# A change to a kernel

A Trainium2 kernel in raw Bass. Each change is traced through the code before it is run; then its result is given, and at the end why.

## The inputs

The reference program's inputs, by name, type and shape:

~~~text
x: float32 [1250, 1024]
src: int32 [21250]
dst: int32 [21250]
edge_weight: float32 [21250]
L0_gnn_bias: float32 [1024]
L1_gnn_rms_w: float32 [1024]
L1_gnn_W_down: float32 [1024, 256]
L1_gnn_Wl: float32 [256, 256]
L1_gnn_Wr: float32 [256, 256]
L1_gnn_att: float32 [4, 64]
L1_gnn_W_up: float32 [256, 1024]
L2_gnn_W: float32 [1024, 1024]
L2_gnn_b: float32 [1024]
L3_gnn_W_self0: float32 [1024, 1024]
L3_gnn_W_neigh0: float32 [1024, 1024]
L3_gnn_b0: float32 [1024]
L3_gnn_W_self1: float32 [1024, 1024]
L3_gnn_W_neigh1: float32 [1024, 1024]
L3_gnn_b1: float32 [1024]
~~~

## The kernel

This version passes the check below. Parts that the changes do not touch are left out, as marked.

~~~python
from contextlib import ExitStack
import concourse.bass as bass
from concourse import mybir
DT = mybir.dt
F32, F32R, I32 = DT.float32, DT.float32r, DT.int32
ALU = mybir.AluOpType
ACT = mybir.ActivationFunctionType
AX = mybir.AxisListType
P = 128
NODES, EDGES = 1250, 21250
FEAT, HID, HEADS = 1024, 256, 4
HEAD_DIM = HID // HEADS
BLOCKS = -(-NODES // P)
ROWS = BLOCKS * P
KB = FEAT // P
HALF = 512
PART = P // 2
QUAD = HALF // P
PAIR = 2 * P
SUB = 55
SUBS = -(-NODES // SUB)
SUB_TILES = 8
# ... lines 23 to 30 left out
CELL = 11
CELL_VIEW = 2 * P
CELL_COLS = CELL * BLOCKS
BATCH = 4
BATCHES = -(-NODES // (CELL * BATCH))
CELLS = BATCH * BATCHES
WEIGHT_BATCHES = -(-FEAT // (CELL * BATCH))
# ... lines 38 to 40 left out
KH = HID // P
QUADS = SUB_TILES // QUAD
# ... lines 43 to 50 left out
class Memory:
    def __init__(self, nc, ctx, stage):
        self.nc, self.ctx, self.stage, self.named, self.gathered, self.gaps = nc, ctx, stage, [], [], 0
    def sb(self, name, shape, dtype=F32, side=None):
        return self.ctx.enter_context(self.nc.sbuf_tensor(f"{self.stage}_{name}", shape, dtype, side=side))
# ... lines 56 to 61 stand in the diff
        self.named.append(self.ctx.enter_context(self.nc.semaphore(f"{self.stage}_{name}")))
        return self.named[-1]
    def sems(self, name, n=2):
        return [self.sem(f"{name}{i}") for i in range(n)]
# ... lines 66 to 68 left out
    def clear(self):
        numbers = sorted(sem.num for sem in self.named)
        ends = [n for n in numbers if n + 1 not in numbers]
        if self.gathered:
            low = min(sem.num for sem in self.gathered)
            self.nc.gpsimd.dma_reset(range(low, low + len(self.gathered)))
        for first, last in zip([n for n in numbers if n - 1 not in numbers], ends):
# ... lines 76 to 89 left out
def setup(nc, io, g, edge_fields):
    with ExitStack() as ctx:
# ... lines 92 to 96 left out
        row = g["row"]
# ... lines 98 to 109 left out
        ranges_loaded, made, ident_step, ident_made, iota_made = (
            m.sem(n) for n in "ranges_loaded made ident_step ident_made iota_made".split())
        found_ready, found_turned, most_ready, most_turned = (
            m.sem(n) for n in "found_ready found_turned most_ready most_turned".split())
        one_ready, row_made = m.sem("one_ready"), m.sem("row_made")
        block = m.block(gpsimd_works=True)
        @block.sync
        def _(sp):
# ... lines 118 to 120 left out
        def _(pool):
            pool.iota(cell_i[:, :], pattern=[[CELL, CELLS]], base=0, channel_multiplier=0).then_inc(made, 1)
            pool.iota(start_i[:, :], pattern=[[GROUP, ROW_GROUPS]], base=0, channel_multiplier=ROW_EDGES)\
                .then_inc(made, 1)
            pool.iota(row_i[:, :], pattern=[[0, 1]], base=0, channel_multiplier=1).then_inc(made, 1)
# ... lines 126 to 129 left out
            pool.iota(iota_i[:, :], pattern=[[1, ROWS]], base=0, channel_multiplier=0).then_inc(iota_made, 1)
# ... lines 131 to 136 left out
        def _(act):
# ... lines 138 to 147 left out
        def _(dve):
# ... lines 149 to 168 left out
            for n in range(2):
                nc.vector.tensor_reduce(found[n][:, 0:CELLS], cell_hit[:, n], AX.X, ALU.max).then_inc(found_ready, 1)
            dve.wait_ge(iota_made, 1)
            nc.vector.tensor_copy(g["iota"][:, :], iota_i[:, :])
# ... lines 173 to 176 left out
            nc.vector.tensor_scalar(cell_first[:, :], most[0][:, :], -1.0, FAR_EDGE, ALU.mult, ALU.add)
            dve.drain()
            nc.vector.tensor_scalar(cell_first[:, :], cell_first[:, :], float(P * ROW_EDGES - GROUP), None, ALU.min)
            dve.drain()
            nc.vector.tensor_scalar(g["cell_row"][:, :], cell_first[:, :], 1.0 / GROUP, None, ALU.mult)\
# ... lines 182 to 190 stand in the diff
            nc.vector.tensor_scalar(rounds[:, :], rounds[:, :], 1.0 / CELL_VIEW, 0.5 - 0.5 / CELL_VIEW, ALU.mult, ALU.add)
            dve.drain()
# ... lines 193 to 196 left out
        def _(pe):
# ... lines 198 to 204 left out
def gather_fields(nc, g, edge_fields, landed):
    nc.gpsimd.indirect_dma_start(g["fields"][:, :, :].rearrange("g e f -> g (e f)"), None,
                                 edge_fields.rearrange("(r n) f -> r (n f)", n=GROUP),
# ... lines 208 to 236 stand in the diff
        key_made, part_made, fields_turned, weight_turned, weight_kept = (
            m.sem(n) for n in "key_made part_made fields_turned weight_turned weight_kept".split())
        src_ready, key_ready, weighted_ready, counted, cells_done, added, weight_out = (
            m.sem(n) for n in "src_ready key_ready weighted_ready counted cells_done added weight_out".split())
# ... lines 241 to 247 stand in the diff
            nc.gpsimd.tensor_scalar(g["cell_row"][:, :], g["cell_row"][:, :], CELL_VIEW // GROUP, None, ALU.add)\
                .then_inc(row_moved, 1)
            pool.wait_ge(row_moved, 1)
# ... lines 251 to 263 stand in the diff
                if b in weights_at:
                    sp.wait_ge(weight_stored, 16 * b)
                if b < WEIGHT_BATCHES:
                    sp.dma_start(wt_d[b * BATCH * CELL:(b + 1) * BATCH * CELL, :]
                                 .rearrange("(c n) (a s) -> (n a) c s", c=BATCH, s=P),
                                 g["weights_held"][0:CELL_COLS, b, :].rearrange("p (c s) -> p c s", c=BATCH))\
# ... lines 270 to 272 left out
                for j in range(BLOCKS):
                    if whole_at[j] == b + 1:
# ... lines 275 to 292 stand in the diff
            for n, held in enumerate((edge_key, edge_src)):
                nc.vector.tensor_copy(held[:, :, :].rearrange("p g t -> p t g"),
                                      turn_ps[0][:, n * 2 * CELLS:(n + 1) * 2 * CELLS]
                                      .rearrange("p (t g) -> p t g", t=2))
            dve.drain()
            def mark(hot, held, b, width, ready):
                wide = [P, 2 * BATCH, width]
                nc.vector.tensor_tensor(
                    hot[:, :, :], g["iota"][:, 0:width].unsqueeze(1).to_broadcast(wide),
                    held[:, b * BATCH:(b + 1) * BATCH, :].rearrange("p g t -> p (g t)").unsqueeze(2).to_broadcast(wide),
                    ALU.is_equal).then_inc(ready, 1)
            def mark_sources(b):
                if b >= 2:
                    dve.wait_ge(counted, b - 1)
                    dve.wait_ge(weighted_ready, min(b - 1, WEIGHT_BATCHES))
                mark(src_hot[b % 2], edge_src, b, P, src_ready)
            def mark_keys(b):
                if b >= 2:
                    dve.wait_ge(cells_done, b - 1)
                mark(key_hot[b % 2], edge_key, b, CELL_COLS, key_ready)
            def add_counts(b):
                nodes = slice(b * BATCH * CELL, (b + 1) * BATCH * CELL)
                held = g["counts_t"][:, :, nodes]
                dve.wait_ge(counted, b + 1)
                nc.vector.tensor_tensor(held, count_ps[b % 2][:, :].rearrange("p (n a) -> p a n", a=BLOCKS),
                                        held.bitcast(F32), ALU.add).then_inc(added, 1)
            def add_weights(b):
                held = g["weights_held"][0:CELL_COLS, b, :]
                dve.wait_ge(cells_done, b + 1)
                nc.vector.tensor_tensor(held, weight_ps[b % 2][:, :], held, ALU.add).then_inc(weight_out, 1)
            def take_degrees(pair):
                dve.drain()
                dve.wait_ge(degrees_summed, pair + 1)
                for j in range(2):
                    nc.vector.tensor_tensor_reduce(unread[:, j, :], degree_ps[:, pair % 2, j * P:(j + 1) * P],
                                                   g["ident"][:, :], 1.0, 0.0, ALU.mult, ALU.add,
                                                   g["degree"][:, 2 * pair + j:2 * pair + j + 1])\
                        .then_inc(degrees_taken, 1)
            mark_sources(0)
            for b in range(BATCHES):
                mark_keys(b)
                if b + 1 < BATCHES:
                    mark_sources(b + 1)
                if 1 <= b <= WEIGHT_BATCHES:
# ... lines 337 to 348 left out
            dve.sem_inc(rooted, 1)
# ... lines 350 to 355 left out
        def _(act):
# ... lines 357 to 362 left out
            def weigh_hot(b):
                s = b % 2
                act.wait_ge(src_ready, b + 1)
                if b >= 2:
                    act.wait_ge(cells_done, b - 1)
                for t in range(2 * BATCH):
                    last = nc.scalar.activation(src_weight[s][:, t, :], src_hot[s][:, t, :].bitcast(F32), ACT.Copy,
                                                scale=edge_weight[:, b * BATCH + t // 2, t % 2:t % 2 + 1])
# ... lines 371 to 380 stand in the diff
            act.wait_ge(rooted, 1)
            nc.scalar.activation(g["root"][:, :], g["degree"][:, :], ACT.Sqrt, bias=g["one"][:, :])\
                .then_inc(rooted, 1)
        @block.tensor
        def _(pe):
            for n, (held, made) in enumerate(((key, key_made), (part, part_made))):
# ... lines 387 to 392 left out
            for t in range(2):
                nc.tensor.transpose(turn_ps[1][:, t * CELLS:(t + 1) * CELLS], weight[:, t * P:(t + 1) * P],
                                    g["ident"][0:CELLS, 0:CELLS]).then_inc(weight_turned, 1)
            def add_cells(b):
# ... lines 397 to 407 left out
                if b < WEIGHT_BATCHES:
# ... lines 409 to 416 left out
                    last.then_inc(cells_done, 1)
                else:
                    pe.wait_ge(counted, b + 1)
                    pe.sem_inc(cells_done, 1)
            def add_degrees(pair):
                pe.wait_ge(added, pair_at[pair])
                if pair >= 2:
                    pe.wait_ge(degrees_taken, 2 * (pair - 1))
                for a in range(BLOCKS):
                    last = nc.tensor.matmul(degree_ps[:, pair % 2, :], ones[:, :],
# ... lines 427 to 442 stand in the diff
                                     bass.IndirectOffsetOnAxis(src[:, a * QUAD + t:a * QUAD + t + 1], 0))\
            .then_inc(landed, 16)
def picked(g, first, end):
    return g["pick"][:, first:end, :].rearrange("p x n -> p (x n)")
def rows(dram, tile):
    return dram[bass.ds(tile * P, P), :]
class WeightSplit:
    def __init__(self, m, name, dram, width, blocks=KB, scale=None):
# ... lines 451 to 456 left out
        self.raw_free = m.sem(f"{name}_raw_free")
        self.hi_ready = m.sem(f"{name}_hi_ready")
# ... lines 459 to 470 left out
    def low(self, dve, nc):
        for k in range(self.blocks):
            dve.wait_ge(self.hi_ready, k + 1)
            scale = 1.0 if self.scale is None else self.scale[:, k:k + 1]
            nc.vector.scalar_tensor_tensor(out=self.lo[:, k, :], in0=self.raw[:, k % self.slots, :], scalar=scale,
                                           in1=self.hi[:, k, :].bitcast(F32), op0=ALU.mult,
                                           op1=ALU.subtract).then_inc(self.raw_free, 1)
    def wait(self, pe, k):
        pe.wait_ge(self.raw_free, k + 1)
def product(nc, out, hi, lo, split, width=FEAT):
    step = min(width, HALF)
    for k in range(split.blocks):
        split.wait(nc.tensor, k)
# ... lines 484 to 489 left out
class Norm:
    def __init__(self, m):
# ... lines 492 to 494 left out
        self.var_ready, self.std_ready = m.sem("ln_var_ready"), m.sem("ln_std_ready")
# ... lines 496 to 499 left out
    def program(self, dve, nc, out, x, n):
# ... lines 501 to 504 left out
        dve.wait_ge(self.std_ready, n)
        nc.vector.reciprocal(self.rstd[:, :], self.rstd[:, :])
# ... lines 507 to 514 stand in the diff
        m = Memory(nc, ctx, "front")
        rms_w = m.sb("rms_w", [P, KB])
        m.half_line()
        w = WeightSplit(m, "down", io["L1_gnn_W_down"], HID, scale=rms_w)
        left = WeightSplit(m, "left", io["L1_gnn_Wl"], HID, blocks=KH)
        right = WeightSplit(m, "right", io["L1_gnn_Wr"], HID, blocks=KH)
# ... lines 521 to 529 stand in the diff
        rms = m.sb("rms", [P, 2, 2])
        down = m.sb("down", [P, HID])
        xl = m.sb("xl", [P, 2, HID])
        xr = [m.sb(f"xr_{part}", [P, 2, HID], F32R) for part in ("hi", "lo")]
# ... lines 534 to 551 left out
        found = m.sb("found", [P, P])
        most = m.sb("most", [P, 1])
# ... lines 554 to 566 stand in the diff
        s = {n: m.sem(n) for n in names.split()}
        x_ready, xt_ready, y_stored = m.sems("x_ready"), m.sems("xt_ready"), m.sems("y_stored")
        xl_stored, xr_stored = m.sems("xl_stored"), m.sems("xr_stored")
        block = m.block()
        def own_messages(engine, first, end, heads):
            for h in heads:
                own_xl = bass.AP(xl_d.tensor, first * SUB * HID + h * HEAD_DIM,
                                 [[HID, OWN_ROWS], [SUB * HID, end - first], [1, HEAD_DIM]])
                engine.dma_start(summed[0:OWN_ROWS, first:end, h, 0:HEAD_DIM], own_xl).then_inc(g["own_loaded"], 16)
# ... lines 576 to 593 left out
                engine.wait_ge(xr_stored[u], 48 * ((tiles + 1 - u) // 2))
        @block.sync
# ... lines 596 to 603 stand in the diff
                u = tile % 2
                if tile >= 2:
                    sp.wait_ge(s["y_ps_free"], tile - 1)
                sp.dma_start(x[:, u, :], rows(io["x"], tile)).then_inc(x_ready[u], 16)
            def store_normed(tile):
                u = tile % 2
                sp.wait_ge(s["normed"], tile + 1)
                sp.dma_start(rows(x1_d, tile), y[:, u, :]).then_inc(y_stored[u], 16)
            def store_heads(tile):
                u = tile % 2
                sp.wait_ge(s["xl_ready"], tile + 1)
                sp.dma_start(rows(xl_d, tile), xl[:, u, :]).then_inc(xl_stored[u], 16)
                sp.wait_ge(s["xr_lo_ready"], tile + 1)
                for d, part in zip(xr_d, xr):
                    sp.dma_start(rows(d, tile), part[:, u, :].bitcast(F32)).then_inc(xr_stored[u], 16)
                sp.wait_ge(s["xr_whole"], tile + 1)
                if tile < BLOCKS - 1:
# ... lines 621 to 627 stand in the diff
            w.load(sp)
            load_plain(1)
            left.load(sp)
            right.load(sp)
            sp.dma_start(att_row[:, :], io["L1_gnn_att"].partition_broadcast(P)).then_inc(s["att_ready"], 16)
            sp.dma_start(dst_held[:, :, :].rearrange("p g n -> p (g n)"), io["dst_by_row"])\
                .then_inc(s["ranges_loaded"], 16)
            sp.dma_start(att[:, :], io["att_cols"]).then_inc(s["att_loaded"], 16)
# ... lines 636 to 667 left out
        def _(pool):
            pool.iota(node_i[:, :], pattern=[[SUB, SUBS]], base=0, channel_multiplier=1).then_inc(s["counted_up"], 1)
            pool.iota(start_i[:, :], pattern=[[FINE, ROW_FINES]], base=0, channel_multiplier=ROW_EDGES)\
                .then_inc(s["counted_up"], 1)
            pool.iota(sub_i[:, :], pattern=[[SUB, SUBS]], base=0, channel_multiplier=0).then_inc(s["counted_up"], 1)
# ... lines 673 to 676 left out
        def _(pe):
            def multiply(tile, half):
                u = tile % 2
                passes = [(part, k) for part in range(3) for k in range(KB)]
# ... lines 681 to 692 stand in the diff
                                                start=(n == 0), stop=(n == len(passes) - 1))
                if half == 1:
                    last.then_inc(s["multiplied"], 1)
            def turn(tile):
                pe.wait_ge(s["normed"], tile + 1)
# ... lines 698 to 702 left out
                last.then_inc(s["turned"], 1)
# ... lines 704 to 714 left out
            def multiply_down(tile):
                pe.wait_ge(s["dt_lo_ready"], tile + 1)
                pe.wait_ge(s["xr_ready"], tile)
                if tile == CLEAR - 1:
                    pe.wait_ge(s["most_ready"], 1)
                if tile == CLEAR:
# ... lines 721 to 727 stand in the diff
                    pe.wait_ge(s["found_ready"], 1)
                    pe.wait_ge(s["xl_ready"], CLEAR - 1)
# ... lines 730 to 743 left out
                    multiply_turned(tile - 1)
        @block.scalar
# ... lines 746 to 753 stand in the diff
                    .then_inc(s["xt_hi_ready"], 1)
            def square_sum(tile):
                u = tile % 2
                act.wait_ge(s["normed"], tile + 1)
# ... lines 758 to 763 left out
            def take_turned(tile):
                act.wait_ge(s["turned"], tile + 1)
# ... lines 766 to 775 left out
            def take_heads(tile):
# ... lines 777 to 779 left out
                    act.wait_ge(xr_stored[u], 48 * (tile // 2))
                nc.scalar.activation(xr[0][:, u, :], xr_ps[:, :], ACT.Copy).then_inc(s["xr_hi_ready"], 1)
# ... lines 782 to 790 stand in the diff
                if tile < BLOCKS:
                    norm.root(act, nc, g, tile + 1)
                    square_sum(tile)
                if tile == 0:
                    act.wait_ge(s["rms_ready"], 16)
# ... lines 796 to 811 left out
            own_messages(act, EARLY * P // SUB, SUBS, range(HEADS // 2, HEADS))
        @block.vector
# ... lines 814 to 820 stand in the diff
                                        xt_hi[u][:, :, :].bitcast(F32), ALU.subtract).then_inc(s["xt_lo_ready"], 1)
            def add_bias(tile):
                u = tile % 2
                dve.wait_ge(x_ready[u], 16 * (tile // 2 + 1))
                nc.vector.tensor_tensor(x[:, u, :], x[:, u, :], bias[:, :], ALU.add).then_inc(s["bias_added"], 1)
            def finish(tile):
                u = tile % 2
                dve.wait_ge(s["bias_added"], tile + 1)
                if tile >= 2:
                    dve.wait_ge(y_stored[u], 16 * (tile // 2))
# ... lines 831 to 837 stand in the diff
                u = tile % 2
                dve.wait_ge(s["squared"], tile + 1)
# ... lines 840 to 846 left out
            def take_turned(tile):
                dve.wait_ge(s["yt_hi_ready"], tile + 1)
                nc.vector.tensor_tensor(yt_lo[:, :, :].rearrange("p b n -> p (b n)"), yt_ps[:, :],
                                        yt_hi[:, :, :].rearrange("p b n -> p (b n)").bitcast(F32),
                                        ALU.subtract).then_inc(s["yt_lo_ready"], 1)
            def take_down(tile):
                dve.wait_ge(s["dt_hi_ready"], tile + 1)
                nc.vector.tensor_tensor(dt_lo[:, :, :].rearrange("p b n -> p (b n)"), dt_ps[:, :],
                                        dt_hi[:, :, :].rearrange("p b n -> p (b n)").bitcast(F32),
                                        ALU.subtract).then_inc(s["dt_lo_ready"], 1)
            def take_heads(tile):
# ... lines 858 to 870 left out
                nc.vector.tensor_reduce(loop_score[:, u, :].rearrange("p (t k) -> p k t", t=2),
                                        loop_sum[:, :].rearrange("p (k t d) -> p k t d", k=KH, t=2),
                                        AX.X, ALU.add).then_inc(s["xr_whole"], 1)
            def begin_ranges():
# ... lines 875 to 883 left out
                nc.vector.tensor_scalar(starts[:, 1, :], starts[:, 0, :], float(FINE), None, ALU.add)
                dve.drain()
                nc.vector.tensor_scalar(starts[:, 0, :], starts[:, 0, :], -1.0, FAR_EDGE, ALU.mult, ALU.add)
                dve.drain()
            def number_nodes():
# ... lines 889 to 894 stand in the diff
                nc.vector.tensor_scalar(g["part_sign"][:, 1:2], row[:, :], float(PART), -1.0, ALU.is_ge, ALU.mult)
                dve.drain()
                nc.vector.tensor_scalar(g["node"][:, :], g["node"][:, :], lower[:, :], 1.0, ALU.add, ALU.add)
                nc.vector.tensor_scalar(held_row[:, 0:1], row[:, :], lower[:, :], None, ALU.add)
# ... lines 899 to 907 left out
                    nc.vector.tensor_copy(g["att_rows"][r:r + PART, k, HEADS + h:HEADS + h + 1], att[r:r + PART, k:k + 1])
            def limit_edges():
# ... lines 910 to 924 left out
                nc.vector.tensor_scalar(rounds[:, :], rounds[:, :], 1.0 / WINDOW, 0.5 - 0.5 / WINDOW, ALU.mult, ALU.add)
                dve.drain()
# ... lines 927 to 936 stand in the diff
            for tile in range(BLOCKS + 2):
                if tile < BLOCKS:
# ... lines 939 to 972 left out
                if tile == CLEAR:
                    nc.vector.memset(best[:, :, :], 0.0)
                    nc.vector.memset(summed[:, :, :, :], 1.0).then_inc(s["best_clear"], 1)
def attention_stage(nc, g, src_d, dst_d, xl_d, xr_d, best, summed, x1_d, mixed_d, fetched, first_src, first_got,
# ... lines 977 to 984 left out
    with nc.Fori(0, rounds) as again, ExitStack() as ctx:
        m = Memory(nc, ctx, "attention")
        def slots(name, shape, dtype=F32, n=2):
# ... lines 988 to 1014 left out
        cleared, nothing_made, nothing_stored = (m.sem(n) for n in "cleared nothing_made nothing_stored".split())
        src_ready, dst_ready, xr_ready, raw_ready = (
            m.sems(f"{n}_ready", k) for n, k in (("src", 3), ("dst", 4), ("xr", 3), ("raw", RAWS)))
        w_high_ready, w_low_ready, next_src, next_loaded, ahead_loaded = (
            m.sem(n) for n in "w_high_ready w_low_ready next_src next_loaded ahead_loaded".split())
        wide_ready = m.sems("wide_ready")
        got_ready = m.sems("got_ready", GOT)
        next_got = m.sem("next_got")
        m.gathered = got_ready + [next_got]
        hot_t_ready, message_ready, scaled_ready, bent_ready, scored, rows_ready, far_ready, spread_out, maxed = (
            m.sem(n) for n in
            "hot_t_ready message_ready scaled_ready bent_ready scored rows_ready far_ready spread_out maxed".split())
        fall_ready, shift_ready, shifted, shifted_out, turned, clamp_ready, exp_ready, keep_ready, hot_ready = (
# ... lines 1028 to 1038 left out
        def held(j, a):
# ... lines 1040 to 1051 left out
        def _(sp):
            def load(j):
# ... lines 1054 to 1073 left out
                held = min(PART, 32 * ((ROWS - j * SUB) // 32))
# ... lines 1075 to 1128 left out
        def _(pool):
# ... lines 1130 to 1144 left out
        def _(pe):
# ... lines 1146 to 1168 left out
                nc.tensor.matmul(row_ps[j % 2][:, :], g["att_rows"][:, k, (1 - a) * HEADS:(1 - a) * HEADS + P],
                                 bent[i % 3][:, :], start=(i % UNITS == 0), stop=(i % UNITS == UNITS - 1),
                                 skip_group_check=True).then_inc(scored, 1)
# ... lines 1172 to 1253 left out
        def _(act):
# ... lines 1255 to 1316 left out
        def _(dve):
# ... lines 1318 to 1323 left out
            def take_max(j, u):
                a, k = half_of(u)
                mask = far[j % 3][:, a * HALF:(a + 1) * HALF]
                unread = weighted[j % 2][:, :, :, :].rearrange("p t h d -> p (t h d)")[:, a * HALF:(a + 1) * HALF]
# ... lines 1328 to 1346 left out
            def find_edges(j):
                dve.wait_ge(dst_ready[j % 4], 16 * (j // 4 + 1))
                shape = [P, SUB_TILES, SUB]
                nc.vector.tensor_tensor(hot[j % 2][:, 0:SUB_TILES, :], g["iota"][:, j * SUB:(j + 1) * SUB].unsqueeze(1)
                                        .to_broadcast(shape), dst[j % 4][:, :].unsqueeze(2).to_broadcast(shape),
                                        ALU.is_equal).then_inc(hot_ready, 1)
# ... lines 1353 to 1449 left out
        self.w_hi = [m.sb(f"w_hi{k}", [P, FEAT], F32R, side="right") for k in range(3)]
        self.w_lo = [m.sb(f"w_lo{k}", [P, FEAT], F32R, side="right") for k in range(3)]
        self.up_hi = [m.sb(f"up_hi{k}", [P, FEAT], F32R, side="right") for k in range(KH)]
        self.up_lo = [m.sb(f"up_lo{k}", [P, FEAT], F32R, side="right") for k in range(KH)]
        self.raw = [m.sb(f"raw{r}", [P, FEAT], side="right") for r in range(KB - 3)]
        self.x = [m.sb(f"x{t}", [P, FEAT], side="right") for t in range(2)]
        self.mixed = [m.sb(f"mixed{t}", [P, HID], side="right") for t in range(4)]
        self.rows = [rows(io["L1_gnn_W_up"], k) for k in range(KH)] + [rows(io["L2_gnn_W"], k) for k in range(KB)]
# ... lines 1458 to 1460 left out
def layers_stage(nc, g, io, mixed_d, x1_d, x2_d, x3_d, self_d, hidden_d, out_d, fetched):
# ... lines 1462 to 1464 left out
    SPLIT, RAWS = len(fetched.w_hi), len(fetched.raw)
# ... lines 1466 to 1485 left out
    with ExitStack() as ctx:
# ... lines 1487 to 1491 left out
        w_hi = [t[:, :] for t in fetched.w_hi + [m.sb(f"w_hi{k}", [P, FEAT], F32R) for k in range(SPLIT, KB)]]
        w_lo = [t[:, :] for t in fetched.w_lo + [m.sb(f"w_lo{k}", [P, FEAT], F32R) for k in range(SPLIT, KB)]]
# ... lines 1494 to 1496 left out
        side = m.sb("side", [P, FEAT])
# ... lines 1498 to 1503 left out
        turn_ps = m.ps("turn_ps", [P, KB * P])
        y_ps = [m.ps(f"y_ps{s}", [P, FEAT]) for s in range(2)]
# ... lines 1506 to 1515 left out
        turned, turned_high, turned_low, multiplied, dense_high, y_ps_free, y_ready = (
# ... lines 1517 to 1530 left out
        def _(sp):
# ... lines 1532 to 1613 left out
        def _(pool):
# ... lines 1615 to 1651 left out
        def _(pe):
# ... lines 1653 to 1775 left out
        def _(act):
# ... lines 1777 to 1840 left out
        def _(dve):
# ... lines 1842 to 1928 left out
            def finish_last():
# ... lines 1930 to 1945 left out
                for h in range(2):
                    columns = slice(h * HALF, (h + 1) * HALF)
                    nc.vector.tensor_scalar(out[:, columns], out[:, columns], norm.mean_var[:, 0:1], norm.rstd[:, :],
                                            ALU.subtract, ALU.mult).then_inc(half_normed, 1)
            dve.sem_inc(mixed_low, 1)
            dve.sem_inc(up_free, 1)
            dve.sem_inc(norm.var_ready, 1)
            dve.sem_inc(y_ready, 1)
# ... lines 1954 to 1993 left out
def graph_layers(nc, io, out):
    def dram(name, shape):
        return nc.dram_tensor(name, shape, F32, kind="Internal").ap()
    x1_d, x2_d, x3_d = (dram(f"x{n}_d", [ROWS, FEAT]) for n in (1, 2, 3))
    self_d, hidden_d = dram("self_d", [ROWS, FEAT]), dram("hidden_d", [ROWS, FEAT])
    xl_d, mixed_d = dram("xl_d", [ROWS, HID]), dram("mixed_d", [ROWS, HID])
    xr_d = [dram(f"xr_{x}_d", [ROWS, HID]) for x in ("hi", "lo")]
    loop_d = dram("loop_d", [ROWS, HEADS])
    wt_d = dram("wt_d", [WEIGHT_BATCHES * BATCH * CELL, ROWS])
    with ExitStack() as ctx:
        m = Memory(nc, ctx, "all")
        m.half_line(side="right")
        g = {
# ... lines 2007 to 2016 left out
            "own_loaded": m.sem("own_loaded"),
            "fields_landed": m.sem("fields_landed"),
            "first_landed": m.sem("first_landed"),
        }
        with ExitStack() as edges:
            m = Memory(nc, edges, "edges")
            g |= {
# ... lines 2024 to 2031 stand in the diff
                "cell_row": m.sb("cell_row", [P, 1], I32),
                "edge_first": m.sb("edge_first", [1, SUBS], I32),
                "rounds": m.sb("rounds", [1, 2], I32),
            }
            with ExitStack() as inner:
                dense = ExitStack()
# ... lines 2038 to 2060 stand in the diff
                                first_src, first_got, dst_wide)
        layers_stage(nc, g, io, mixed_d, x1_d, x2_d, x3_d, self_d, hidden_d, out, fetched)
def kernel(**inputs):
# ... lines 2064 to 2091 left out
    io = {n: nc.dram_tensor(f"in_{n}", a.shape, mybir.dt.from_np(a.dtype), kind="ExternalInput").ap()
# ... lines 2093 to 2097 left out
~~~

## The check

Each version is built for the chip and then run in the instruction-level simulator with its race detector on. The run must end, and the outputs must be finite and agree with the reference within bounds. A version can fail by a data race, a semaphore race, a deadlock, NaN or inf, wrong values, a read of memory that it has not written, or a refusal by the build. The simulator fills memory that was never written with NaN and refuses most reads of bytes that still belong to an earlier tile.

## Change 1, to the kernel above

~~~diff
--- before.py
+++ after.py
@@ -56,6 +56,8 @@
     def half_line(self, side=None):
         self.gaps += 1
         return self.sb(f"gap{self.gaps}", [P, LINE // 2], side=side)
+    def at(self, name, shape, offset, dtype=F32):
+        return self.nc.alloc_sbuf_tensor_at(f"{self.stage}_{name}", shape, dtype, offset=offset)
     def ps(self, name, shape):
         return self.ctx.enter_context(self.nc.psum_tensor(f"{self.stage}_{name}", shape, F32))
     def sem(self, name):
@@ -182,9 +184,6 @@
                 .then_inc(row_made, 1)
             nc.vector.tensor_tensor(cell_span[:, :], most[1][:, :], cell_first[:, :], ALU.subtract)\
                 .then_inc(most_ready, 1)
-            nc.vector.tensor_scalar(g["pick"][:, :, :],
-                                    g["iota"][:, 0:QUADS * HEADS].unsqueeze(2).to_broadcast([P, QUADS * HEADS, PART]),
-                                    row[:, :], None, ALU.is_equal)
             dve.wait_ge(most_turned, 1)
             nc.vector.tensor_reduce(rounds[:, :], most_t[:, :], AX.X, ALU.max)
             dve.drain()
@@ -208,29 +207,32 @@
                                  bass.IndirectOffsetOnAxis(g["cell_row"][0:CELLS, :], 0)).then_inc(landed, 16)
 def load_table(nc, g, function):
     nc.scalar.activation(g["table_loaded"][:, :], g["one"][:, :], function)
-def build_graph(nc, g, edge_fields, wt_d, w_hi, w_lo, xt_first, xt_d):
+def build_graph(nc, g, edge_fields, wt_d, w_hi, w_lo, xt, first_hi, first_lo, first_at, first_ps, xt_d):
     COUNT_LAG = 1
     whole_at = [min(-(-(j + 1) * P // (CELL * BATCH)), BATCHES) for j in range(BLOCKS)]
     pair_at = whole_at[1::2]
     weights_at = [-(-(k + 1) * P // (CELL * BATCH)) for k in range(KB)]
     high_at = [at + 3 for at in weights_at]
+    first_steps = [(part, k) for part in range(3) for k in range(KB - 1)] + [(part, KB - 1) for part in range(3)]
+    STEPS = 4
     rounds = nc.values_load(g["rounds"][0:1, 0:1], min_val=1, max_val=CELL_ROUNDS)
     with nc.Fori(0, rounds), ExitStack() as ctx:
         m = Memory(nc, ctx, "build")
         fields = g["fields"]
         key, part, weight = (fields[:, :, n].bitcast(F32) for n in range(FIELDS))
-        src_high = m.sb("src_high", [CELLS, CELL_VIEW], I32)
+        scratch = m.sb("scratch", [P, CELL_VIEW], I32)
+        src_high = scratch[0:CELLS, :]
         edge_key = m.sb("edge_key", [P, CELLS, 2])
         edge_src = m.sb("edge_src", [P, CELLS, 2])
         edge_weight = m.sb("edge_weight", [P, CELLS, 2])
         key_hot = [m.sb(f"key_hot{s}", [P, 2 * BATCH, CELL_COLS], F32R) for s in range(2)]
         src_hot = [m.sb(f"src_hot{s}", [P, 2 * BATCH, P], F32R) for s in range(2)]
-        src_weight = [m.sb(f"src_weight{s}", [P, 2 * BATCH, P]) for s in range(2)]
+        src_weight = [m.at(f"src_weight{s}", [P, 2 * BATCH, P], place) for s, place in enumerate(first_at)]
         ones = m.sb("ones", [P, P], F32R)
-        unread = m.sb("unread", [P, 2, P])
+        unread = scratch[:, :].bitcast(F32).rearrange("p (j n) -> p j n", j=2)
         count_ps = [m.ps(f"count_ps{s}", [P, BATCH * CELL_COLS]) for s in range(2)]
         weight_ps = [m.ps(f"weight_ps{s}", [CELL_COLS, BATCH * P]) for s in range(2)]
-        turn_ps = [m.ps(f"turn_ps{s}", [P, HALF]) for s in range(2)]
+        turn_ps = [first_ps[:, s * HALF:(s + 1) * HALF] for s in range(2)]
         degree_ps = m.ps("degree_ps", [P, 2, PAIR])
         next_landed, row_moved = m.sem("next_landed"), m.sem("row_moved")
         m.gathered = [next_landed]
@@ -241,7 +243,8 @@
         degrees_summed, degrees_taken, rooted, weight_stored, counts_stored = (
             m.sem(n) for n in "degrees_summed degrees_taken rooted weight_stored counts_stored".split())
         raw_ready = m.sems("raw_ready", KB)
-        first_ready = m.sem("first_ready")
+        first_ready, first_high, first_low, w_high, w_low, first_multiplied = (
+            m.sem(n) for n in "first_ready first_high first_low w_high w_low first_multiplied".split())
         block = m.block(gpsimd_works=True)
         @block.gpsimd
         def _(pool):
@@ -251,13 +254,21 @@
             pool.wait_ge(fields_turned, 4)
             pool.wait_ge(weight_turned, 2)
             gather_fields(nc, g, edge_fields, next_landed)
+            for k in range(KB):
+                if k == KB - 1:
+                    pool.wait_ge(first_high, 1)
+                    nc.gpsimd.tensor_tensor(first_lo[:, :, :], xt[0][:, :, :], first_hi[:, :, :].bitcast(F32),
+                                            ALU.subtract).then_inc(first_low, 1)
+                pool.wait_ge(w_high, k + 1)
+                nc.gpsimd.tensor_tensor(w_lo[:, k, :], w_lo[:, k, :].bitcast(F32), w_hi[:, k, :].bitcast(F32),
+                                        ALU.subtract).then_inc(w_low, 1)
             pool.wait_ge(next_landed, 16)
         @block.sync
         def _(sp):
             def load_weights(k):
                 sp.dma_start(w_lo[:, k, :].bitcast(F32), wt_d[k * P:(k + 1) * P, 0:FEAT]).then_inc(raw_ready[k], 16)
-            sp.dma_start(xt_first[:, :, :].rearrange("p b n -> p (b n)"), rows(xt_d, 0))\
-                .then_inc(first_ready, 16)
+            for n in range(2):
+                sp.dma_start(xt[n][:, :, :].rearrange("p b n -> p (b n)"), rows(xt_d, n)).then_inc(first_ready, 16)
             for b in range(BATCHES):
                 if b < WEIGHT_BATCHES:
                     sp.wait_ge(weight_out, b + 1)
@@ -275,18 +286,18 @@
                         sp.wait_ge(added, b + 1)
                         sp.dma_start(g["counts_d"][j * P:(j + 1) * P, :].rearrange("p (a n) -> p a n", n=P),
                                      g["counts_t"][:, :, j * P:(j + 1) * P].bitcast(F32)).then_inc(counts_stored, 16)
-            sp.wait_ge(first_ready, 16)
+            sp.wait_ge(first_ready, 32)
             sp.wait_ge(counts_stored, 16 * BLOCKS)
         @block.vector
         def _(dve):
             nc.vector.memset(ones[:, :].bitcast(F32), 1.0)
             dve.wait_ge(g["fields_landed"], 16)
-            nc.vector.tensor_scalar(src_high[:, :], fields[:, :, 1], 7, None, ALU.logical_shift_right)
+            nc.vector.tensor_scalar(src_high, fields[:, :, 1], 7, None, ALU.logical_shift_right)
             nc.vector.tensor_scalar(key, fields[:, :, 0], g["cell_base"][0:CELLS, :], float(BLOCKS),
                                     ALU.subtract, ALU.mult)
             dve.drain()
             nc.vector.tensor_scalar(fields[:, :, 1], fields[:, :, 1], P - 1, None, ALU.bitwise_and)
-            nc.vector.tensor_tensor(key, key, src_high[:, :], ALU.add).then_inc(key_made, 1)
+            nc.vector.tensor_tensor(key, key, src_high, ALU.add).then_inc(key_made, 1)
             dve.drain()
             nc.vector.tensor_copy(part, fields[:, :, 1]).then_inc(part_made, 1)
             dve.wait_ge(fields_turned, 4)
@@ -371,10 +382,16 @@
                 last.then_inc(weighted_ready, 1)
             def split_weights(k):
                 act.wait_ge(raw_ready[k], 16)
-                nc.scalar.activation(w_hi[:, k, :], w_lo[:, k, :].bitcast(F32), ACT.Copy)
+                nc.scalar.activation(w_hi[:, k, :], w_lo[:, k, :].bitcast(F32), ACT.Copy).then_inc(w_high, 1)
+            def split_first():
+                act.wait_ge(first_ready, 32)
+                act.wait_ge(cells_done, WEIGHT_BATCHES)
+                nc.scalar.activation(first_hi[:, :, :], xt[0][:, :, :], ACT.Copy).then_inc(first_high, 1)
             for b in range(BATCHES):
                 if b < WEIGHT_BATCHES:
                     weigh_hot(b)
+                if b == WEIGHT_BATCHES:
+                    split_first()
                 for k in range(KB):
                     if high_at[k] == b:
                         split_weights(k)
@@ -427,16 +444,37 @@
                                             g["counts_t"][:, a, pair * PAIR:(pair + 1) * PAIR],
                                             start=(a == 0), stop=(a == BLOCKS - 1))
                 last.then_inc(degrees_summed, 1)
+            def multiply_first(steps):
+                for n in steps:
+                    part, k = first_steps[n]
+                    if n == 0:
+                        pe.wait_ge(first_high, 1)
+                    if part == 0:
+                        pe.wait_ge(w_high, k + 1)
+                    if part == 1 and k == 0:
+                        pe.wait_ge(first_low, 1)
+                    if part == 2:
+                        pe.wait_ge(w_low, k + 1)
+                    held, weight = ((first_hi, w_hi), (first_lo, w_hi), (first_hi, w_lo))[part]
+                    for a in range(0, FEAT, HALF):
+                        last = nc.tensor.matmul(first_ps[:, a:a + HALF], held[:, k, :], weight[:, k, a:a + HALF],
+                                                start=(n == 0), stop=(n == len(first_steps) - 1))
+                if steps[-1] == len(first_steps) - 1:
+                    last.then_inc(first_multiplied, 1)
             pe.wait_ge(weight_kept, 1)
             for b in range(BATCHES + 1):
                 if b < BATCHES:
                     add_cells(b)
+                if WEIGHT_BATCHES <= b < BATCHES - 1:
+                    multiply_first(range((b - WEIGHT_BATCHES) * STEPS, (b - WEIGHT_BATCHES + 1) * STEPS))
                 for pair in range(BLOCKS // 2):
                     if pair_at[pair] + COUNT_LAG + 1 == b:
                         add_degrees(pair)
             for pair in range(BLOCKS // 2):
                 if pair_at[pair] + COUNT_LAG + 1 > BATCHES:
                     add_degrees(pair)
+            multiply_first(range((BATCHES - 1 - WEIGHT_BATCHES) * STEPS, len(first_steps)))
+            pe.wait_ge(first_multiplied, 1)
 def gather_half(nc, got, src, a, xl_d, landed):
     for t in range(QUAD):
         nc.gpsimd.indirect_dma_start(got[:, t, :], None, xl_d,
@@ -507,8 +545,8 @@
         dve.drain()
         return nc.vector.tensor_scalar(out, x, self.mean_var[:, 0:1], self.rstd[:, :], ALU.subtract,
                                        ALU.mult)
-def front_stage(nc, g, io, w_hi, w_lo, xt_first, x1_d, xl_d, xr_d, loop_d, best, summed, first_src, first_got,
-                dst_wide):
+def front_stage(nc, g, io, w_hi, w_lo, xt, first_hi, first_lo, first_ps, x1_d, xl_d, xr_d, loop_d, best, summed,
+                first_src, first_got, dst_wide):
     EARLY, CLEAR = BLOCKS - 3, 4
     LAST_ROW, OWN_ROWS = (BLOCKS - 1) * P, 56
     with ExitStack() as ctx:
@@ -521,9 +559,8 @@
         bias = m.sb("bias", [P, FEAT])
         x = m.sb("x", [P, 2, FEAT])
         y = m.sb("y", [P, 2, FEAT])
-        xt_hi = [m.sb(f"xt_hi{u}", [P, KB, P], F32R) for u in range(2)]
-        xt_lo = [m.sb(f"xt_lo{u}", [P, KB, P], F32R) for u in range(2)]
-        xt = [xt_first, m.sb("xt1", [P, KB, P])]
+        xt_hi = [first_hi, m.sb("xt_hi1", [P, KB, P], F32R)]
+        xt_lo = [first_lo, m.sb("xt_lo1", [P, KB, P], F32R)]
         yt_hi = m.sb("yt_hi", [P, KB, P], F32R)
         yt_lo = m.sb("yt_lo", [P, KB, P], F32R)
         square = first_got[:, :, :].rearrange("p t d -> p (t d)")
@@ -554,13 +591,13 @@
         edge_limits = m.sb("edge_limits", [1, 2 * SUBS])
         rounds = m.sb("rounds", [1, 1])
         y_ps = m.ps("y_ps", [P, FEAT])
-        yt_ps = m.ps("yt_ps", [P, KB * P])
+        yt_ps = first_ps
         down_ps = m.ps("down_ps", [P, HID])
         dt_ps = m.ps("dt_ps", [P, HID])
         xl_bank = m.ps("xl_bank", [P, HALF])
         xl_ps, found_t, most_t = xl_bank[:, 0:HID], xl_bank[:, HID:HID + P], xl_bank[0:1, HID + P:HID + 2 * P]
         xr_ps = m.ps("xr_ps", [P, HID])
-        names = "rms_ready bias_ready w_lo_ready xt_hi_ready xt_lo_ready multiplied y_ps_free bias_added normed turned " \
+        names = "rms_ready bias_ready xt_hi_ready xt_lo_ready multiplied y_ps_free bias_added normed turned " \
                 "squared yt_hi_ready yt_lo_ready down_whole down_ready down_turned dt_hi_ready dt_lo_ready " \
                 "xl_whole xl_ready xr_hi_ready xr_lo_ready xr_ready xr_whole att_ready best_clear first_loaded last_scored " \
                 "counted_up ranges_loaded att_loaded found_ready found_turned most_ready most_turned limits_taken edges_found"
@@ -596,8 +633,8 @@
         def _(sp):
             def load_turned(tile):
                 u = tile % 2
-                if tile >= 2:
-                    sp.wait_ge(s["xt_lo_ready"], tile - 1)
+                if tile >= 3:
+                    sp.wait_ge(s["xt_lo_ready"], tile - 2)
                 sp.dma_start(xt[u][:, :, :].rearrange("p b n -> p (b n)"), rows(io["x_t"], tile))\
                     .then_inc(xt_ready[u], 16)
             def load_plain(tile):
@@ -621,7 +658,6 @@
                     sp.dma_start(rows(loop_d, tile), loop_score[:, u, :]).then_inc(xr_stored[u], 16)
                 else:
                     last_scores(sp, 0)
-            load_turned(1)
             load_plain(0)
             sp.dma_start(bias[:, :], io["L0_gnn_bias"].partition_broadcast(P)).then_inc(s["bias_ready"], 16)
             sp.dma_start(rms_w[:, :], io["rms_cols"]).then_inc(s["rms_ready"], 16)
@@ -681,12 +717,11 @@
                 for n in range(half * len(passes) // 2, (half + 1) * len(passes) // 2):
                     part, k = passes[n]
                     if n == 0:
-                        pe.wait_ge(s["xt_hi_ready"], tile + 1)
-                        pe.wait_ge(s["y_ps_free"], tile)
+                        pe.wait_ge(s["xt_hi_ready"], tile)
+                        if tile >= 2:
+                            pe.wait_ge(s["y_ps_free"], tile)
                     if part == 1 and k == 0:
-                        pe.wait_ge(s["xt_lo_ready"], tile + 1)
-                    if part == 2 and tile == 0:
-                        pe.wait_ge(s["w_lo_ready"], k + 1)
+                        pe.wait_ge(s["xt_lo_ready"], tile)
                     held, weight = ((xt_hi, w_hi), (xt_lo, w_hi), (xt_hi, w_lo))[part]
                     for a in range(0, FEAT, HALF):
                         last = nc.tensor.matmul(y_ps[:, a:a + HALF], held[u][:, k, :], weight[:, k, a:a + HALF],
@@ -721,7 +756,8 @@
                     pe.wait_ge(s["limits_taken"], 2)
                 product(nc, xl_ps, dt_hi, dt_lo, left, width=HID)
                 product(nc, xr_ps, dt_hi, dt_lo, right, width=HID).then_inc(s["xl_whole"], 1)
-            for tile in range(BLOCKS + 2):
+            pe.sem_inc(s["multiplied"], 1)
+            for tile in range(1, BLOCKS + 2):
                 if tile < BLOCKS:
                     multiply(tile, 0)
                 if tile == CLEAR + 1:
@@ -746,8 +782,8 @@
         def _(act):
             def split_x(tile):
                 u = tile % 2
-                if tile >= 1:
-                    act.wait_ge(xt_ready[u], 16 * ((tile + 1) // 2 if u else tile // 2))
+                if tile >= 2:
+                    act.wait_ge(xt_ready[u], 16 * (tile // 2))
                 if tile >= 2:
                     act.wait_ge(s["multiplied"], tile - 1)
                 nc.scalar.activation(xt_hi[u][:, :, :], xt[u][:, :, :], ACT.Copy)\
@@ -782,9 +818,8 @@
                 if tile >= 2:
                     act.wait_ge(xl_stored[u], 16 * (tile // 2))
                 nc.scalar.activation(xl[:, u, :], xl_ps, ACT.Copy).then_inc(s["xl_ready"], 1)
-            split_x(0)
+            split_x(1)
             load_table(nc, g, ACT.Sqrt)
-            split_x(1)
             for tile in range(BLOCKS + 2):
                 if tile >= 2:
                     take_heads(tile - 2)
@@ -814,7 +849,7 @@
         def _(dve):
             def split_x(tile):
                 u = tile % 2
-                dve.wait_ge(s["xt_hi_ready"], tile + 1)
+                dve.wait_ge(s["xt_hi_ready"], tile)
                 if tile >= 2:
                     dve.wait_ge(s["multiplied"], tile - 1)
                 nc.vector.tensor_tensor(xt_lo[u][:, :, :], xt[u][:, :, :],
@@ -831,7 +866,8 @@
                     dve.wait_ge(s["squared"], tile - 1)
                     dve.wait_ge(s["turned"], tile - 1)
                 dve.wait_ge(s["multiplied"], tile + 1)
-                nc.vector.tensor_tensor(y[:, u, :], y_ps[:, :], x[:, u, :], ALU.add).then_inc(s["y_ps_free"], 1)
+                nc.vector.tensor_tensor(y[:, u, :], (y_ps if tile else first_ps)[:, :], x[:, u, :], ALU.add)\
+                    .then_inc(s["y_ps_free"], 1)
                 dve.drain()
                 norm.program(dve, nc, y[:, u, :], y[:, u, :], tile + 1).then_inc(s["normed"], 1)
             def scale_down(tile):
@@ -889,6 +925,9 @@
                 row = g["row"]
                 nc.vector.tensor_copy(g["ident_r"][:, :], g["ident"][:, :])
                 nc.vector.memset(g["att_rows"][:, :, :], 0.0)
+                nc.vector.tensor_scalar(g["pick"][:, :, :],
+                                        g["iota"][:, 0:QUADS * HEADS].unsqueeze(2)
+                                        .to_broadcast([P, QUADS * HEADS, PART]), row[:, :], None, ALU.is_equal)
                 nc.vector.tensor_copy(g["node"][:, :], node_i[:, :])
                 nc.vector.tensor_scalar(lower[:, :], row[:, :], float(PART), -float(PART), ALU.is_ge, ALU.mult)
                 nc.vector.tensor_scalar(g["part_sign"][:, 0:1], row[:, :], float(PART), -1.0, ALU.is_lt, ALU.mult)
@@ -927,10 +966,6 @@
                 nc.vector.tensor_scalar(rounds[:, :], rounds[:, :], 1.0, None, ALU.max)
                 dve.drain()
                 nc.vector.tensor_copy(g["rounds"][:, 1:2], rounds[:, :])
-            split_x(0)
-            for k in range(KB):
-                nc.vector.tensor_tensor(w_lo[:, k, :], w_lo[:, k, :].bitcast(F32), w_hi[:, k, :].bitcast(F32),
-                                        ALU.subtract).then_inc(s["w_lo_ready"], 1)
             split_x(1)
             dve.wait_ge(s["bias_ready"], 16)
             add_bias(0)
@@ -2024,8 +2059,6 @@
                 "iota": m.sb("iota", [P, ROWS]),
                 "node": m.sb("node", [P, SUBS]),
                 "part_sign": m.sb("part_sign", [P, 2]),
-                "pick": m.sb("pick", [P, QUADS * HEADS, PART], F32R),
-                "att_rows": m.sb("att_rows", [P, KH, P + 2 * HEADS]),
                 "far_node": m.sb("far_node", [P, SUBS]),
                 "row": m.sb("row", [P, 1]),
                 "cell_base": m.sb("cell_base", [P, 1]),
@@ -2038,23 +2071,31 @@
                 m = Memory(nc, dense, "dense")
                 w_hi = m.sb("w_hi", [P, KB, FEAT], F32R, side="right")
                 w_lo = m.sb("w_lo", [P, KB, FEAT], F32R, side="right")
-                xt_first = m.sb("xt_first", [P, KB, P], side="right")
+                xt = [m.sb(f"xt{n}", [P, KB, P], side="right") for n in range(2)]
+                first_hi = m.sb("first_hi", [P, KB, P], F32R, side="right")
+                first_at = [nc.sbuf_top]
+                first_lo = m.sb("first_lo", [P, KB, P], F32R, side="right")
+                first_at.append(nc.sbuf_top)
+                first_ps = m.ps("first_ps", [P, FEAT])
                 with ExitStack() as tables:
                     m = Memory(nc, tables, "held")
                     g["counts_t"] = m.sb("counts_t", [P, BLOCKS, ROWS], F32R)
                     g["fields"] = m.sb("fields", [CELLS, CELL_VIEW, FIELDS], I32)
                     g["weights_held"] = m.sb("weights_held", [P, WEIGHT_BATCHES, BATCH * P])
                     setup(nc, io, g, io["edge_fields"])
-                    build_graph(nc, g, io["edge_fields"], wt_d, w_hi, w_lo, xt_first, io["x_t"])
+                    build_graph(nc, g, io["edge_fields"], wt_d, w_hi, w_lo, xt, first_hi, first_lo, first_at, first_ps,
+                                io["x_t"])
                 m = Memory(nc, inner, "heads")
+                g["pick"] = m.sb("pick", [P, QUADS * HEADS, PART], F32R)
+                g["att_rows"] = m.sb("att_rows", [P, KH, P + 2 * HEADS])
                 best = m.sb("best", [P, SUBS, KH])
                 summed = m.sb("summed", [PART, SUBS, HEADS, HEAD_DIM + 1])
                 first_src = m.sb("first_src", [P, SUB_TILES], I32)
                 m.half_line()
                 first_got = m.sb("first_got", [P, QUAD, HID])
                 dst_wide = m.sb("dst_wide", [P, WINDOW], I32)
-                front_stage(nc, g, io, w_hi, w_lo, xt_first, x1_d, xl_d, xr_d, loop_d, best, summed, first_src,
-                            first_got, dst_wide)
+                front_stage(nc, g, io, w_hi, w_lo, xt, first_hi, first_lo, first_ps, x1_d, xl_d, xr_d, loop_d, best,
+                            summed, first_src, first_got, dst_wide)
                 dense.close()
                 fetched = Fetched(Memory(nc, ctx, "fetched"), io)
                 attention_stage(nc, g, io["src_held"], io["dst_held"], xl_d, xr_d, best, summed, x1_d, mixed_d, fetched,
~~~

### Trace

1. Hunks in order.
 - `Memory.at` places SBUF tensors at a fixed offset.
 - `setup` drops the `pick` write.
 - `build_graph` gains `xt`, `first_*` arguments and 24 `first_steps`. `src_high` and `unread` share `scratch`, `src_weight` goes to `first_at`, and `turn_ps` becomes halves of `first_ps`.
 - New semaphores are `first_high`, `first_low`, `w_high`, `w_low`, `first_multiplied`; `first_ready` now goes to 32.
 - Pool takes the low parts, ACT gets `split_first`, PE gets `multiply_first`.
 - `front_stage` loses tile 0's product, `w_lo_ready`, `split_x(0)` and `load_turned(1)`. Counts shift by one, `yt_ps = first_ps`, and `pick` is made in front.
 - `graph_layers` moves `pick`, `att_rows` and the allocations.

2. Constants: WEIGHT_BATCHES = ceil(1024/44) = 24, BATCHES = ceil(1250/44) = 29, KB = 8. `weights_at` = 3,6,...,24 and `high_at` = 6,9,...,27. All of these are below 29, so every `split_weights(k)` runs and `w_high` reaches 8.

3. Overlay sizes: `src_weight` is 8*128*4 = 4096 bytes per partition, as are `first_hi` and `first_lo`. `first_at` takes `nc.sbuf_top` after each right-side allocation, so if the right side grows down, `src_weight0` lies on `first_hi` and `src_weight1` on `first_lo`. The two functions behind this are not printed; nothing visible contradicts it.

4. Can `split_first` overwrite weights that PE still reads? `weigh_hot` runs only for b < 24. `split_first` does `act.wait_ge(cells_done, WEIGHT_BATCHES)`, and the increments 1 to 24 are `last.then_inc(cells_done, 1)` on matmuls. MATMULs complete in program order, as the Trainium skill's TensorE page states, so count 24 covers the batches through 23, in both slots. Pool writes `first_lo` only after `first_high`, which comes after that same wait. The overlay is closed.

5. Pool's in-place `w_lo` subtract reads raw bytes that the DMA wrote. ACT waits `raw_ready[k]` and increments `w_high` when its read of `w_lo` and write of `w_hi` complete; Pool waits `w_high, k + 1`. Each k is a separate slice, so consecutive Pool instructions do not depend on each other across cores. All operands are SBUF, legal for GpSimd. Its output dtype F32R is the one DVE wrote before; the Trainium skill does not say more on that.

6. `first_steps` has 7*3 + 3 = 24 entries, each (part, k) once. PE issues 0–3 at b=24, 4–7 at 25, 8–11 at 26, 12–15 at 27, and 16–23 in the tail ((29-1-24)*4 = 16). Step 6 = (0,6) needs `w_high` 7; step 7 = (1,0) needs `first_low`; step 14 = (2,0) needs `w_low` 1; step 21 = (0,7) needs `w_high` 8.

7. Is there a cycle in those waits? ACT at b=24 runs `split_first` and then k=6. `raw_ready[6]` was issued at SP's b=21, which needs `weight_out` 22 from earlier cells. That gives `w_high` 7 without PE passing b=24. Pool then does k=0..6, waits `first_high` and issues `first_low`, so PE's step 7 at b=25 proceeds. `w_high` 8 comes from ACT's b=27, with its load at SP's b=24 needing `weight_out` 24; DVE gives that from `cells_done` 24. PE asks for it only in the tail. Degree pairs have `pair_at` 6,12,18,24,29; the last falls in the tail before `multiply_first`. DVE depends on PE but none of the new producers depends on late PE work. No cycle appears.

8. `first_ps` is 1024 fp32, two banks. PE's first write at b=24 must follow DVE's reads of `turn_ps[0]` and the reads of `turn_ps[1]`. The first copies precede a `dve.drain()` and the marks that PE must see; `pe.wait_ge(weight_kept, 1)` stands before the loop for the second. Both halves get `start` at n=0, each in its own bank, and no other group uses those banks afterwards.

9. PSUM in build: 2 count + 2 weight + 1 degree + 2 first = 7 banks. Front: 2 + 2 + 1 + 1 + 1 + 1 = 8. `setup`'s own PSUM is not printed.

10. SBUF in build: right +12288 (`xt1`, `first_hi`, `first_lo`); left -8192 (`src_weight`), -1024 (`unread`), -2048 (`pick` 8*64*4), -1088 (`att_rows` 2*136*4). Net is -64 bytes. Front has the same tensors in other places. `setup` grows by 9152 bytes, but its total cannot be formed. Its former peak lacked build's roughly 28 KiB of own tiles, so no excess is shown.

11. `scratch`: `src_high` is last read by the `key` add, then `dve.drain()`; `take_degrees` starts with a drain before writing `unread`. The view is 2*128 of 256 columns. All users are DVE.

12. Repeated rounds: PE ends with `pe.wait_ge(first_multiplied, 1)`, SP waits `first_ready` 32, and Pool's low parts are all waited for by PE. Two DMAs share `first_ready`, but both readers ask for the full 32. A round that redoes `src_weight` and the product leaves the last, complete product.

13. Front counts. `pe.sem_inc(s["multiplied"], 1)` stands for tile 0, whose matmuls finished in build; it is issued before any tile 1 matmul, so `multiplied >= 2` still means tile 1. `xt_hi_ready` gets 1 from `split_x(1)`, and `multiply(tile)` waits `tile`: 1 for tile 1, 2 for tile 2, 9 for tile 9. `xt_lo_ready` runs the same way.

14. Loads: tile 2 goes to `xt[0]`, whose build readers are finished (PE's final wait implies `first_high` and `first_low`). Tile 3 goes to `xt[1]` after `xt_lo_ready` 1, i.e. tile 1's subtract, itself after ACT's read. Tile 4 waits 2. `xt_ready[u]` targets 16*(tile//2): tile 2 →16, tile 3 →16, tile 4 →32, matching now that tile 1's load has gone.

15. Reuse of `xt_hi[0]` by `split_x(2)` waits `multiplied` 1, correct for build's product. `multiply(1)` drops `y_ps_free`: `y_ps` was not written before. `multiply(2)` waits 2, i.e. DVE's read of tile 1.

16. `yt_ps` shares `first_ps`: `turn(0)` waits `normed` 1, which comes after `finish(0)` reads `first_ps` and drains. Later turns never meet `first_ps` as a product because `finish` picks `y_ps` for tile above 0.

17. PE's loop from 1 skips iteration 0. Its middle lines are not printed; the visible call is `multiply_turned(tile - 1)`, with nothing for tile 0 except the product.

18. `pick`: written in `number_nodes` from `iota` and `row`, both persistent from `setup`; the printed reader, `picked`, returns slices for later use. `att_rows` is memset there too. `heads` lies in `inner`, alive through attention.

19. Weighing: no fault follows from the printed lines. The riskiest new access is ACT's write of `first_hi` over `src_weight0`, closed by `act.wait_ge(cells_done, WEIGHT_BATCHES)`. Residual doubt lies in the unseen placement helper and `setup` space. The forecast is a pass.

Verdict before the run: it passes the check (chance of passing: 77 in 100).

### Result

The version passed the check. It also gave the right result on a Trainium2 chip.

## Why change 1 passed

A near version failed with a data race:

~~~text
RaceCondition: Single-core race (core 0)
WRITE(build_unread) without proper synchronization with prior op WRITE(build_unread) which is DVE instruction #80, but this WRITE is only synchronized with DVE instructions through #79.
Prior Instruction I-425 : DVE TENSOR_TENSOR_REDUCE wait:S[build_degrees_summed]>=1 out=[dt.float32@build_unread_set:[[128, 128], [1, 128]], dt.float32@all_degree_set:[[10, 128], [1, 1]]] in=[dt.float32@build_degree_ps_set:[[512, 128], [1, 128]], dt.float32@all_ident_set:[[128, 128], [1, 128]], 0, 1] isa_opcode=174 verify=True op_name=TENSOR_TENSOR_REDUCE rd1_en=True subdim=0 shape=CustomDveShape.TTSS imm2=0.0 row=1 perf_max=0 stateful=False 
[cut]
~~~

From that version to this one (the hunks that bear on the fault; one other is left out):

~~~diff
--- before.py
+++ after.py
@@ -221,5 +221,6 @@
         fields = g["fields"]
         key, part, weight = (fields[:, :, n].bitcast(F32) for n in range(FIELDS))
-        src_high = m.sb("src_high", [CELLS, CELL_VIEW], I32)
+        scratch = m.sb("scratch", [P, CELL_VIEW], I32)
+        src_high = scratch[0:CELLS, :]
         edge_key = m.sb("edge_key", [P, CELLS, 2])
         edge_src = m.sb("edge_src", [P, CELLS, 2])
@@ -229,5 +230,5 @@
         src_weight = [m.at(f"src_weight{s}", [P, 2 * BATCH, P], place) for s, place in enumerate(first_at)]
         ones = m.sb("ones", [P, P], F32R)
-        unread = m.sb("unread", [P, P])
+        unread = scratch[:, :].bitcast(F32).rearrange("p (j n) -> p j n", j=2)
         count_ps = [m.ps(f"count_ps{s}", [P, BATCH * CELL_COLS]) for s in range(2)]
         weight_ps = [m.ps(f"weight_ps{s}", [CELL_COLS, BATCH * P]) for s in range(2)]
@@ -335,5 +336,5 @@
                 dve.wait_ge(degrees_summed, pair + 1)
                 for j in range(2):
-                    nc.vector.tensor_tensor_reduce(unread[:, :], degree_ps[:, pair % 2, j * P:(j + 1) * P],
+                    nc.vector.tensor_tensor_reduce(unread[:, j, :], degree_ps[:, pair % 2, j * P:(j + 1) * P],
                                                    g["ident"][:, :], 1.0, 0.0, ALU.mult, ALU.add,
                                                    g["degree"][:, 2 * pair + j:2 * pair + j + 1])\
~~~

The easiest place to break was the unused full output of the two back-to-back degree reductions. `take_degrees` drains once, then runs `for j in range(2)` with no drain between the two `tensor_tensor_reduce` instructions.

The near version had `unread = m.sb("unread", [P, P])` and wrote `unread[:, :]` both times. Its message reports a WRITE(build_unread) against the prior WRITE(build_unread), DVE instruction #80, synchronized only through #79. The part of the message shown prints only the prior instruction, I-425; its wait on `build_degrees_summed` at 1 marks it as the `j = 0` reduction of pair 0. Every later call of `take_degrees` drains first, so the later write that fits is the `j = 1` reduction of the same call.

The passing version views `scratch` as two blocks of 128 columns and writes `unread[:, j, :]`, so the two writes are disjoint. The kernel before the change had the same protection through `unread = m.sb("unread", [P, 2, P])`.

Within a round, the other reuses of `scratch` are separated by drains. One follows the `key` add, the last reader of `src_high`, and each `take_degrees` begins with `dve.drain()`, which also separates one pair from the next.

The deciding rule comes from the message: in this check, program order on DVE does not by itself order two writes of the same bytes. The Trainium skill's VectorE page measures only the same-engine read-after-write case. The near version on a chip: not run.

The trace in hindsight. The forecast was right. Step 11 came nearest: it names the drains and the "2*128 of 256 columns", but does not say that the two undrained reductions need separate halves, the point the near version's race shows.

Step 8 is false at "no other group uses those banks afterwards". A further round transposes into `turn_ps`, halves of `first_ps`, and front's turns write `yt_ps = first_ps`; step 16 covers the front turns.

Recounted and correct: the 24 steps, `high_at` 6 to 27, seven and eight banks, net -64 bytes, 9152 bytes for `setup`.

Steps 3, 10 and 17 rested on left-out lines or helpers. The pass settles that the build finds space and that this test ran without a reported overlap; the chip run gave the right result.

To carry over. When a scratch output that is not read is shrunk or merged with another buffer, check that successive VectorE instructions with no drain or wait between them still write disjoint parts, and that a wait or an explicit drain separates each reuse of the same part.
